# A change to a kernel

A Trainium2 kernel in Tile for eight cores. Each change is traced through the code before it is run; then its result is given, and at the end why.

## The inputs

From the reference program:

~~~python
kernel_name = 'mk_audio_tower_d1_tok_audfeat256_r4_027551'
~~~

The reference program's inputs, by name, type and shape, before any split over the cores:

~~~text
x: bfloat16 [128, 375, 64]
L0_tok_A_log: bfloat16 [3, 64, 64]
L0_tok_D: bfloat16 [3, 64]
L0_tok_W_dbc: bfloat16 [3, 129, 64]
L0_tok_W_dt: bfloat16 [3, 64, 1]
L0_tok_b_dt: bfloat16 [3, 64]
L0_attn_Lambda_re: bfloat16 [64]
L0_attn_Lambda_im: bfloat16 [64]
L0_attn_B: bfloat16 [64, 64, 2]
L0_attn_C: bfloat16 [64, 64, 2]
L0_attn_D: bfloat16 [64]
L0_attn_log_step: bfloat16 [64, 1]
L0_ffn_router_w: bfloat16 [32, 64]
L0_ffn_router_b: bfloat16 [32]
L0_ffn_W1: bfloat16 [32, 64, 16]
L0_ffn_b1: bfloat16 [32, 16]
L0_ffn_W2: bfloat16 [32, 16, 64]
L0_ffn_b2: bfloat16 [32, 64]
~~~

## The kernel

This version passes the check below. Parts that the changes do not touch are left out, as marked.

~~~python
import ml_dtypes
import numpy as np
from concourse import mybir
BF = mybir.dt.bfloat16
F32 = mybir.dt.float32
F16 = mybir.dt.float16
I32 = mybir.dt.int32
ALU = mybir.AluOpType
ACT = mybir.ActivationFunctionType
AX = mybir.AxisListType
STEPS = (372, 186, 93)
# ... lines 12 to 18 stand in the diff
def _consts():
    p = np.arange(128)
    t8, bp = (p // 8) % 8, p % 8
    cols = {}
    cols["ident"] = np.eye(128)
    cols["i2"] = (p[:, None] % 64 == np.arange(64)[None]).astype(float)
    cols["m8t"] = (t8[:, None] == np.arange(8)[None]).astype(float)
    cols["m8"] = (bp[:, None] == np.arange(8)[None]).astype(float)
    h = p // 64
    c = np.arange(64)
    ct, cb, ch = c // 16, (c // 2) % 8, c % 2
    cols["spair"] = 0.5 * ((t8[:, None] // 2 == ct) & (bp[:, None] == cb) & (h[:, None] == ch))
    c = np.arange(128)
    ct, cb, ch = c // 16, (c // 2) % 8, c % 2
# ... lines 33 to 50 left out
def _body(tc, nc, ins, outs, cst, ps):
    V, S, G, T = nc.vector, nc.scalar, nc.gpsimd, nc.tensor
# ... lines 53 to 56 left out
    def K(name, rows=128):
        o, n = off[name]
        return ct[0:rows, o : o + n]
    NXT = 47
# ... lines 61 to 69 left out
        xv = x[:, 0:368, :].rearrange("b (k t) e -> b t k e", t=8)
# ... lines 71 to 91 left out
    G.dma_start(out=ct[:], in_=cd[:, :])
# ... lines 93 to 95 left out
    G.dma_start(out=wd[:], in_=ins["L0_tok_W_dbc"][:, 0:1, :].rearrange("l c e -> c l e"))
    G.dma_start(out=wt[:], in_=ins["L0_tok_W_dt"][:, :, :].rearrange("l e c -> c l e"))
    for h in range(2):
        G.dma_start(out=brow[64 * h : 64 * h + 1, :, :], in_=ins["L0_tok_b_dt"][:, :].unsqueeze(0))
# ... lines 100 to 105 left out
        for i, nm in enumerate(("L0_attn_Lambda_re", "L0_attn_Lambda_im")):
            nc.sync.dma_start(out=prm[64 * h : 64 * h + 64, i : i + 1], in_=ins[nm][:].unsqueeze(1))
        nc.sync.dma_start(out=prm[64 * h : 64 * h + 64, 2:3], in_=ins["L0_attn_log_step"][:, :])
    bt = cst.tile([64, 64, 2], BF, name="bt")
    cc = cst.tile([64, 64, 2], BF, name="cc")
    dd = cst.tile([64, 1], BF, name="dd")
    rw = cst.tile([32, 64], BF, name="rw")
    w1 = cst.tile([65, 512], BF, name="w1")
    w2 = cst.tile([128, 4, 64], BF, name="w2")
    b2w = cst.tile([32, 64], BF, name="b2w")
    rwt = cst.tile([65, 32], BF, name="rwt")
# ... lines 117 to 123 left out
    nc.sync.dma_start(out=w2[:], in_=ins["L0_ffn_W2"][:, :, :].flatten_outer_dims().rearrange("(c p) d -> p c d", p=128))
    nc.sync.dma_start(out=b2w[:], in_=ins["L0_ffn_b2"][:, :])
    ident = K("ident")
    i2 = K("i2")
    def psu():
        return ps.tile([128, 512], F32, name="u", bufs=2)
    def psm():
        return ps.tile([128, 512], F32, name="misc")
    sc = cst.tile([128, 16], F32, name="sc")
    ang = cst.tile([128, 2, 96], F32, name="ang")
# ... lines 134 to 147 stand in the diff
    G.tensor_copy(out=bdf[:], in_=bd[:])
    abf = mp.tile([128, 3, 64], BF, name="abf")
    HS = (slice(0, 64), slice(64, 128))
    S.activation(out=abf[:].rearrange("p l n -> p (l n)"), in_=al[:].rearrange("p l n -> p (l n)"), func=ACT.Exp)
    W = []
    def wu_piece(eng, wu, l, e0, e1):
        eng.tensor_tensor(
            out=wu[:, e0:e1, :],
            in0=abf[:, l, :].unsqueeze(1).to_broadcast([128, e1 - e0, 64]),
            in1=i2[:, e0:e1].unsqueeze(2).to_broadcast([128, e1 - e0, 64]),
            op=ALU.mult,
        )
# ... lines 160 to 183 stand in the diff
    add = sch.add
    E = mybir.EngineType
    groups = [((0, 256, "HA"), (256, 512, "HB")), ((0, 512, "H1"),), ((0, 512, "H2"),)]
    blk = [[dict() for _ in range(n)] for n in nblk]
    mt = [dict(), dict(), dict()]
    xav = [dict(), dict(), dict()]
    stepop = [dict(), dict(), dict()]
    brel = [dict(), dict(), dict()]
    aops = [dict(), dict(), dict()]
    ublk = [[dict() for _ in range((s + UB[l] - 1) // UB[l])] for l, s in enumerate(STEPS)]
    def xload(k0):
        ks = range(k0, min(k0 + 2, NXT))
        n = 64 * len(ks)
        st = {}
        def pe():
            st["p"] = psm()
            for i, k in enumerate(ks):
# ... lines 201 to 209 stand in the diff
    def ufront(l, kb):
        wu, w2b, wbc, dup = W[l]
        ub = UB[l]
# ... lines 213 to 219 stand in the diff
        if kb >= NU[l]:
            war = [stepop[l][ub * (kb - NU[l] + 1) - 2]]
        if kb >= 2:
            war.append(aops[l][kb - 2])
        xdep = [o for k in subs for o in xav[l][k]]
# ... lines 225 to 231 stand in the diff
            B["sp"] = wk.tile([128, 128], F32, name="sp", bufs=3)
            S.activation(out=B["sp"][:, 0:N], in_=B["p"][:, 0:N], func=ACT.Abs)
        def exp_():
            S.activation(out=B["sp"][:, 0:N], in_=B["sp"][:, 0:N], func=ACT.Exp, scale=-1.0)
        def ln_():
            S.activation(out=B["sp"][:, 0:N], in_=B["sp"][:, 0:N], func=ACT.Ln, bias=1.0)
        def dT_():
            B["dT"] = wk.tile([128, N], BF, name=f"dT{l}")
# ... lines 240 to 246 stand in the diff
                T.matmul(B["pu"][HS[1 - i], 0:N], lhsT=i2[hs, :], rhs=B["dT"][hs], start=True, stop=True)
        def dTs_():
            B["dTs"] = wk.tile([128, N], BF, name=f"dTs{l}")
            S.activation(out=B["dTs"][:], in_=B["pu"][:, 0:N], func=ACT.Copy)
        o1 = add("PM", N * 1.03, xdep + war, pe1, vt, acquire="misc", ni=8)
        oa = add("A", 51 + N * 0.834, [o1], abs_, vt)
        oe = add("A", 94 + N * 0.834, [oa], exp_, vt)
        ol = add("A", 94 + N * 0.834, [oe], ln_, vt)
        od = add("V", 68 + N * 1.04, [ol], dT_, vt - 20, release="misc")
        B["dxT_op"] = add("G", 135 + N * 2, [od], dxT_, vt - 20)
# ... lines 257 to 263 left out
        for g in range(ng):
# ... lines 265 to 272 left out
            def ex(g=g):
                S.activation(
                    out=B["a"][:, :, ne * g : ne * g + ne].rearrange("p c e -> p e c"),
                    in_=B[f"u{g}"][:].rearrange("p (e c) -> p e c", e=ne),
                    func=ACT.Exp,
                    scale=-1.0,
                )
            v = vt + sc_ * g / 2
            o = add("PS", 133, [ots] + wuop[l] + ([last] if last else []), lambda f=u1: f(0), v, acquire="u", ni=2 * ne)
            o = add("PS", 133, [o], lambda f=u1: f(ne // 2), v, ni=2 * ne)
            last = o
            ox_ = add("A", 478, [o], ex, v, release="u")
        aops[l][kb] = ox_
    def sfront(l, k):
# ... lines 287 to 293 stand in the diff
        ns = NS[l]
        war = [stepop[l][8 * (k - ns + 1) - 1], brel[l][k - ns]] if k >= ns else []
        c2 = B["c2"] = ct2[l][k % ns]
# ... lines 297 to 312 stand in the diff
                    out=c2[hs, :, :, h],
                    in_=B["p"][hs, 0:64].rearrange("p (t b) -> p t b", b=8),
                    func=ACT.Copy,
                    scale=0.5 if l < 2 else 1.0,
                )
        def cb_():
            junk = wk.tile([128, 64], BF, name="junk")
            B["cb"] = wk.tile([128, 1], F32, name=f"cb{l}")
            V.scalar_tensor_tensor(
                out=junk[:], in0=B["rw"][:, 0, :], scalar=1.0, in1=B["rw"][:, 1, :], op0=ALU.mult, op1=ALU.mult, accum_out=B["cb"][:]
            )
        def Bd_():
            B["Bd"] = wk.tile([128, 8, 64], BF, name=f"Bd{l}", bufs=ns)
            G.tensor_mul(
                out=B["Bd"][:],
                in0=B["rw"][:, 0:1, :].to_broadcast([128, 8, 64]),
                in1=K("m8t").unsqueeze(2).to_broadcast([128, 8, 64]),
            )
        def dxd_():
            B["dxd"] = wk.tile([128, 8, 64], BF, name=f"dxd{l}", bufs=ns)
            G.tensor_mul(
                out=B["dxd"][:],
                in0=B["rw"][:, 2:3, :].to_broadcast([128, 8, 64]),
                in1=K("m8").unsqueeze(2).to_broadcast([128, 8, 64]),
# ... lines 337 to 358 stand in the diff
        vt = sc_ * t + 60 * l
        B = blk[l][k]
        t1 = t + 1
        k1 = t1 // UB[l]
        if t1 >= STEPS[l]:
            return
        mb = MB[l]
        r1 = t1 % UB[l]
        ng = len(groups[l])
        outs_ = []
        for gi, (lo, hi, tag) in enumerate(groups[l]):
            key = (t, gi)
            n = hi - lo
            st = {}
            def outer(lo=lo, hi=hi, tag=tag, st=st):
                st["H"] = H = ps.tile([128, 512], F32, name=tag)
                for hs in HS:
                    T.matmul(
# ... lines 377 to 381 left out
                        skip_group_check=True,
# ... lines 383 to 386 left out
            def mul(lo=lo, hi=hi, st=st, gi=gi):
                if (t1 % 2 == 0 or t1 == 1) and gi == 0:
                    mt[l][t1 // 2] = wk.tile([128, 2, 512], BF, name=f"m{l}", bufs=mb)
# ... lines 390 to 410 left out
        stepop[l][t] = outs_[-1]
    def burst(l, k):
        lo8, hi = 8 * k, min(8 * k + 8, STEPS[l])
        sc_ = 2**l
        vt = sc_ * (hi + 2)
        B = blk[l][k]
        n = 64 if l < 2 else 128
        ops = B["ops"]
        def c():
            y = B["y"] = ps.tile([128, 512], F32, name="y")
            T.matmul(
# ... lines 422 to 427 stand in the diff
                for q in range(4):
                    T.matmul(
                        y[:, co + 4 * q : co + 4 * q + 4],
                        lhsT=mt[l][t // 2][:, t % 2, 128 * q : 128 * q + 128],
                        rhs=B["c2"][:, i, 2 * q : 2 * q + 2, :].rearrange("p a b -> p (a b)"),
                        start=False,
                        stop=t == hi - 1 and q == 3,
# ... lines 435 to 441 stand in the diff
            def ev():
                for h, hs in enumerate(HS):
                    src = B["y"][hs, 0:64].rearrange("p (t q a b) -> p t q a b", q=4, a=2, b=2)[:, 0:nt, :, h, :]
                    dst = xT[l + 1][hs, 32 * k : 32 * k + 8 * nt].rearrange("p (t q b) -> p t q b", q=4, b=2)
                    S.activation(out=dst, in_=src, func=ACT.Copy)
# ... lines 447 to 466 stand in the diff
        S.activation(out=dl, in_=prm[:, 2:3], func=ACT.Exp)
    def trig_r():
        V.tensor_copy(out=sc[:, 0:2], in_=prm[:, 0:2])
        V.tensor_mul(out=thn, in0=lim, in1=dl)
        V.tensor_scalar(out=ang[:, 1, :], in0=K("tt"), scalar1=thn, scalar2=1.0 / (2.0 * np.pi), op0=ALU.mult, op1=ALU.mult)
        V.tensor_scalar(out=ang[:, 0, :], in0=ang[:, 1, :], scalar1=0.25, scalar2=None, op0=ALU.add)
        V.tensor_copy(out=angi[:], in_=ang[:])
        V.tensor_tensor(out=ang[:], in0=ang[:], in1=angi[:], op=ALU.subtract)
    def trig_sin():
        S.activation(out=r_, in_=lre, func=ACT.Exp, scale=dl)
# ... lines 477 to 489 stand in the diff
                if (t + 1) % UB[l] == 0 and t + 1 < STEPS[l]:
# ... lines 491 to 500 stand in the diff
    LAT = {"PM": 250.0, "PS": 250.0, "PC": 250.0, "V": 140.0, "A": 190.0, "G": 190.0}
    SAME = {"PM": 0.0, "PS": 0.0, "PC": 0.0, "V": 70.0, "A": 140.0, "G": 70.0}
    PE = ("PM", "PS", "PC")
    def __init__(self):
        self.ops = []
        self.locks = {"misc": [0.0], "u": [0.0, 0.0], "y": [0.0]}
    def add(self, eng, dur, deps, emit, vt, acquire=None, release=None, ni=0, crit=False):
        o = _Op(eng, dur, deps, emit, vt, acquire, release, len(self.ops), ni)
        o.crit = crit
        self.ops.append(o)
        return o
    def run(self):
        free = {k: 0.0 for k in self.LAT}
        pe, mode, slots, block = 0.0, 0, 0, 0.0
# ... lines 515 to 523 left out
        while left:
# ... lines 525 to 548 left out
            fin = st + o.dur
# ... lines 550 to 565 left out
            if o.release:
                self.locks[o.release].append(fin + self.LAT[o.eng])
            for s in o.succ:
                s.n -= 1
                same = s.eng == o.eng or (s.eng in self.PE and o.eng in self.PE)
                s.ready = max(s.ready, fin + (self.SAME if same else self.LAT)[o.eng])
                if s.n == 0:
                    avail.append(s)
class _Op:
    def __init__(self, eng, dur, deps, emit, vt, acquire, release, idx, ni):
# ... lines 576 to 769 stand in the diff
~~~

## The check

Each version is built for the chip and then run in the instruction-level simulator with its race detector on. The run must end, and the outputs must be finite and agree with the reference within bounds. A version can fail by a data race, a semaphore race, a deadlock, NaN or inf, wrong values, a read of memory that it has not written, or a refusal by the build. The simulator fills memory that was never written with NaN and refuses most reads of bytes that still belong to an earlier tile. Tile gives a tile its slot at its first write; tiles of one tag take their slots in the order in which the code first writes them, while other ready work may be reordered; a deadlock over slots is found when the kernel is built. The race detector takes semaphore waits and drains, with what follows from them, as order. Queue order serves between TensorE's matmuls and transposes, except in the row-tile case below; on another engine it does not order a compute instruction's write after an earlier compute instruction's read, whatever the distance. It also counts as data races, when nothing orders them, two engines on one PSUM bank and 32-partition quadrant, reads included; two matmuls from different row tiles of one tiling mode into one bank and quadrant; and two Pool instructions in which different Q7 cores both read or both write the same 16 partitions, the cores being counted from each operand's start partition. A wait on an engine's compute instruction covers its earlier compute instructions. Most reads of SBUF or PSUM bytes last written under another tensor's name are refused, padding included.

## Change 1, to the kernel above

~~~diff
--- before.py
+++ after.py
@@ -12,7 +12,8 @@
 UB = (16, 8, 8)
 NU = (3, 2, 2)
 NS = (4, 2, 2)
-MB = (8, 6, 6)
+GATE = 60
+MB = (7, 5, 5)
 TWO_PI = 6.2831850
 def input_shard_spec():
     return {"x": (("core_a", "core_b", "hbm"), None, None)}
@@ -134,14 +135,14 @@
     angi = cst.tile([128, 2, 96], I32, name="angi")
     trig = cst.tile([128, 2, 96], F32, name="trig")
     cosT, sinT = trig[:, 0, :], trig[:, 1, :]
-    x3 = cst.tile([128, 12, 128], F32, name="x3")
+    ob = cst.tile([128, 12, 64], BF, name="ob")
     with tc.issue_after(pre0.ins):
         with tc.sbuf_pool(name="wk", bufs=2) as wk, tc.sbuf_pool(name="mp", bufs=1) as mp:
             _main(**{k: v for k, v in locals().items()})
         with tc.sbuf_pool(name="fp", bufs=1, reuse_waits="tile") as fp:
-            _final(tc, nc, ins, outs, fp, ps, V, S, G, T, K, ident, i2, psu, psm, sc, cosT, sinT, bt, cc, dd, rw, rwt, w1, w2, b2w, x3)
+            _gather(tc, nc, outs, fp, ob)
 def _main(tc, nc, ins, outs, mp, wk, ps, V, S, G, T, K, xr, al, wr, wd, wt, bd, brow, prm, ang, angi, bt, cc, dd, rw, w1, w2, b2w, rwt,
-          ident, i2, psu, psm, sc, trig, NXT, x3, **_):
+          ident, i2, psu, psm, sc, trig, NXT, ob, **_):
     lre, lim, dl, r_, thn = (sc[:, i : i + 1] for i in range(5))
     cosT, sinT = trig[:, 0, :], trig[:, 1, :]
     bdf = mp.tile([128, 3], F32, name="bdf")
@@ -160,24 +161,29 @@
     for l in range(3):
         wu = mp.tile([128, 64, 64], BF, name=f"wu{l}")
         wall = mp.tile([128, 192], BF, name=f"wall{l}")
-        dup = mp.tile([128, 64], BF, name=f"dup{l}")
+        dup = mp.tile([128, 128], BF, name=f"dup{l}")
         p = psm()
         for hs in HS:
             T.matmul(p[hs, 0:64], lhsT=wd[:, l, :], rhs=wt[:, l, :], start=True, stop=True)
         for hs in HS:
             T.matmul(p[hs, 64:192], lhsT=wr[:, l, :], rhs=ident, start=True, stop=True)
         V.tensor_copy(out=wall[:], in_=p[:, 0:192])
-        V.tensor_scalar(out=dup[:], in0=i2, scalar1=bdf[:, l : l + 1], scalar2=None, op0=ALU.mult)
+        V.tensor_scalar(
+            out=dup[:].rearrange("p (b e) -> p b e", b=2), in0=i2.unsqueeze(1).to_broadcast([128, 2, 64]),
+            scalar1=bdf[:, l : l + 1], scalar2=0.5 if l < 2 else 1.0, op0=ALU.mult, op1=ALU.mult,
+        )
         if l == 0:
             wu_piece(V, wu, 0, 0, 40)
             wu_piece(G, wu, 0, 40, 64)
         W.append((wu, wall[:, 0:64], wall[:, 64:192], dup))
-    xT = [mp.tile([128, n * 64], BF, name=f"xT{l}") for l, n in enumerate((48, 24, 12))]
-    for l, n in enumerate((376, 186, 93)):
+    xT = [None] + [mp.tile([128, n * 64], BF, name=f"xT{l}") for l, n in ((1, 24), (2, 12))]
+    x0t = {}
+    for l, n in ((1, 186), (2, 93)):
         V.memset(xT[l][:, 8 * n :], 0.0)
     ct2 = [[mp.tile([128, 8, 8, 2], BF, name=f"ct2{l}_{i}") for i in range(NS[l])] for l in range(3)]
+    xd = [[mp.tile([128, 8, 8, 2], BF, name=f"xd{l}_{i}") for i in range(NS[l])] for l in range(3)]
     for l in range(3):
-        for tl in ct2[l]:
+        for tl in ct2[l] + xd[l]:
             V.memset(tl[:], 0.0)
     nblk = [(s + 7) // 8 for s in STEPS]
     sch = Sched()
@@ -201,9 +207,13 @@
                 for hs in HS:
                     T.matmul(st["p"][hs, 64 * i : 64 * i + 64], lhsT=xr[hs, k, :], rhs=i2[hs, :], start=True, stop=True)
         def ev():
-            S.activation(out=xT[0][:, 64 * k0 : 64 * k0 + n], in_=st["p"][:, 0:n], func=ACT.Copy)
+            x0t[k0 // 2] = xt = wk.tile([128, 128], BF, name="xT0", bufs=4)
+            if n < 128:
+                V.memset(xt[:, n:], 0.0)
+            S.activation(out=xt[:, 0:n], in_=st["p"][:, 0:n], func=ACT.Copy)
         vt = 8 * k0 - 40
-        o = add("PM", 66, [], pe, vt, acquire="misc", ni=8)
+        war = [brel[0][k0 - 7]] if k0 >= 8 else []
+        o = add("PM", 66, war, pe, vt, acquire="misc", ni=8)
         o = add("A", 158, [o], ev, vt, release="misc")
         for k in ks:
             xav[0][k] = [o]
@@ -213,7 +223,7 @@
         N = 8 * ub
         sc_ = 2**l
         vt = sc_ * ub * kb - 14
-        xb = xT[l][:, N * kb : N * kb + N]
+        xv = lambda: x0t[kb][:] if l == 0 else xT[l][:, N * kb : N * kb + N]
         B = ublk[l][kb]
         subs = [k for k in range(kb * ub // 8, (kb + 1) * ub // 8) if k < nblk[l]]
         war = []
@@ -225,7 +235,7 @@
         def pe1():
             p = B["p"] = psm()
             for i, hs in enumerate(HS):
-                T.matmul(p[hs, 0:N], lhsT=w2b[hs], rhs=xb[hs], start=True, stop=False, skip_group_check=True)
+                T.matmul(p[hs, 0:N], lhsT=w2b[hs], rhs=xv()[hs], start=True, stop=False, skip_group_check=True)
             for hs in HS:
                 T.matmul(p[hs, 0:N], lhsT=brow[hs, l, :], rhs=K("ones")[hs, 0:N], start=False, stop=True, skip_group_check=True)
         def abs_():
@@ -240,7 +250,7 @@
             V.scalar_tensor_tensor(out=B["dT"][:], in0=B["p"][:, 0:N], scalar=0.0, in1=B["sp"][:, 0:N], op0=ALU.max, op1=ALU.add)
         def dxT_():
             B["dxT"] = wk.tile([128, N], BF, name=f"dxT{l}")
-            G.tensor_mul(out=B["dxT"][:], in0=B["dT"][:], in1=xb)
+            G.tensor_mul(out=B["dxT"][:], in0=B["dT"][:], in1=xv())
         def swap_():
             B["pu"] = psu()
             for i, hs in enumerate(HS):
@@ -287,7 +297,7 @@
         wu, w2b, wbc, dup = W[l]
         sc_ = 2**l
         vt = sc_ * 8 * k - 12
-        xb = xT[l][:, 64 * k : 64 * k + 64]
+        xv = lambda: x0t[k // 2][:, 64 * (k % 2) : 64 * (k % 2) + 64] if l == 0 else xT[l][:, 64 * k : 64 * k + 64]
         B = blk[l][k]
         kb, r = divmod(k, UB[l] // 8)
         U = ublk[l][kb]
@@ -297,16 +307,14 @@
         def pe2():
             p = B["p"] = psm()
             for hs in HS:
-                T.matmul(p[hs, 64:192], lhsT=xb[hs], rhs=wbc[hs, :], start=True, stop=True)
+                T.matmul(p[hs, 64:192], lhsT=xv()[hs], rhs=wbc[hs, :], start=True, stop=True)
             for hs in HS:
                 T.matmul(p[hs, 192:256], lhsT=U["dxT"][hs, 64 * r : 64 * r + 64], rhs=i2[hs, :], start=True, stop=True)
             for hs in HS:
-                T.matmul(p[hs, 256:320], lhsT=xb[hs], rhs=dup[hs], start=True, stop=True)
-            for hs in HS:
-                T.matmul(p[hs, 0:64], lhsT=wbc[hs, 64:128], rhs=xb[hs], start=True, stop=True)
+                T.matmul(p[hs, 0:64], lhsT=wbc[hs, 64:128], rhs=xv()[hs], start=True, stop=True)
         def rw_():
-            B["rw"] = wk.tile([128, 4, 64], BF, name=f"rw{l}", bufs=ns)
-            S.activation(out=B["rw"][:].rearrange("p a e -> p (a e)"), in_=B["p"][:, 64:320], func=ACT.Copy)
+            B["rw"] = wk.tile([128, 3, 64], BF, name=f"rw{l}", bufs=ns)
+            S.activation(out=B["rw"][:].rearrange("p a e -> p (a e)"), in_=B["p"][:, 64:256], func=ACT.Copy)
         def c2_():
             for h, hs in enumerate(HS):
                 S.activation(
@@ -337,22 +345,21 @@
             )
         def w_():
             B["w"] = wk.tile([128, 2, 64], BF, name=f"w{l}", bufs=ns)
-            V.scalar_tensor_tensor(
-                out=B["w"][:],
-                in0=B["rw"][:, 2:3, :].to_broadcast([128, 2, 64]),
-                scalar=B["cb"][:],
-                in1=B["rw"][:, 3:4, :].to_broadcast([128, 2, 64]),
-                op0=ALU.mult,
-                op1=ALU.add,
+            G.tensor_scalar(
+                out=B["w"][:], in0=B["rw"][:, 2:3, :].to_broadcast([128, 2, 64]), scalar1=B["cb"][:], scalar2=None, op0=ALU.mult
             )
-        o1 = add("PM", 170, xav[l][k] + war + [U["dxT_op"]], pe2, vt, acquire="misc", ni=16)
-        orw = add("A", 264, [o1], rw_, vt)
+        def xd_():
+            for h, hs in enumerate(HS):
+                G.tensor_copy(out=xd[l][k % ns][hs, :, :, h], in_=xv()[hs].rearrange("p (t b) -> p t b", b=8))
+        o1 = add("PM", 137, xav[l][k] + war + [U["dxT_op"]], pe2, vt, acquire="misc", ni=12)
+        orw = add("A", 211, [o1], rw_, vt)
         oc = add("A", 160, [o1, orw], c2_, vt, release="misc")
         oB = add("G", 995, [orw], Bd_, vt)
         oD = add("G", 995, [orw], dxd_, vt)
         ocb = add("V", 135, [orw], cb_, vt + 10)
-        ow = add("V", 196, [ocb], w_, vt + 10)
-        B["ops"] = dict(Bd=oB, dxd=oD, w=ow, c2=oc)
+        ow = add("G", 500, [ocb], w_, vt + 10)
+        ox = add("G", 352, xav[l][k] + war, xd_, vt + 10)
+        B["ops"] = dict(Bd=oB, dxd=oD, w=ow, c2=oc, xd=ox)
     def steps(l, t):
         k, i = divmod(t, 8)
         sc_ = 2**l
@@ -422,6 +429,10 @@
                 y[:, 0:n], lhsT=B["w"][:].rearrange("p a e -> p (a e)"), rhs=K("spair" if l < 2 else "sfull"),
                 start=True, stop=False, skip_group_check=True,
             )
+            xz, dup = xd[l][k % NS[l]], W[l][3]
+            for s in range(2 if l < 2 else 1):
+                rhs = xz[:, s::2, :, :] if l < 2 else xz[:]
+                T.matmul(y[:, 0:n].rearrange("p (t b h) -> p t b h", b=8, h=2), lhsT=dup[:], rhs=rhs, start=False, stop=False, skip_group_check=True)
             for t in range(max(lo8, 1), hi):
                 i = t % 8
                 co = 16 * (i // 2 if l < 2 else i)
@@ -435,7 +446,7 @@
                         skip_group_check=True,
                     )
         ts = [t for t in range(max(lo8, 1), hi)]
-        o = add("PC", 40 + 108 * len(ts), [ops["w"], ops["c2"]] + [stepop[l][t - 1] for t in ts[-1:]], c, vt, acquire="y", ni=2 + 8 * len(ts))
+        o = add("PC", 110 + 108 * len(ts), [ops["w"], ops["c2"], ops["xd"]] + [stepop[l][t - 1] for t in ts[-1:]], c, vt, acquire="y", ni=6 + 8 * len(ts))
         nt = hi - lo8
         if l < 2:
             nt //= 2
@@ -447,20 +458,13 @@
             o = add("A", 156, [o], ev, vt, release="y")
             xav[l + 1].setdefault(k // 2, []).append(o)
         else:
-            parts = []
-            for h in range(2):
-                t0 = lo8
-                while t0 < hi:
-                    tg = t0 // 12
-                    t1 = min(hi, 12 * tg + 12)
-                    parts.append((h, t0, t1, tg))
-                    t0 = t1
             def ev():
-                for h, t0, t1, tg in parts:
-                    src = B["y"][HS[h], 0:128].rearrange("p (t q a b) -> p t q a b", q=4, a=2, b=2)[:, t0 - lo8 : t1 - lo8, :, h, :]
-                    dst = x3[HS[h], t0 - 12 * tg : t1 - 12 * tg, :].rearrange("p j (g b q a) -> p j q a b g", b=2, q=4, a=2)[:, :, :, h, :, tg]
+                for h in range(2):
+                    src = B["y"][HS[h], 0:128].rearrange("p (t q a b) -> p t q a b", q=4, a=2, b=2)[:, 0:nt, :, h, :]
+                    dst = x3[HS[h], k % 4, 0:nt, :].rearrange("p t (b q a) -> p t q a b", b=2, q=4)[:, :, :, h, :]
                     S.activation(out=dst, in_=src, func=ACT.Copy)
-            o = add("A", 84 * len(parts), [o], ev, vt, release="y")
+            o = add("A", 210, [o] + ([rop[k - 4]] if k >= 4 else []), ev, vt, release="y")
+            chunk(k, o)
         brel[l][k] = o
     lre, lim, dl, r_, thn = (sc[:, i : i + 1] for i in range(5))
     def trig_dl():
@@ -477,13 +481,286 @@
         S.activation(out=trig[:], in_=ang[:], func=ACT.Sin, scale=TWO_PI)
         S.preload_act_table_set("natural_log_exp_and_others")
     wuop = [[], [], []]
-    for k0 in range(0, NXT, 2):
-        xload(k0)
+    F = {}
+    rop = {}
+    scans, fins = {}, {}
+    carry = {}
+    def ft(name, shape, dt=F32, bufs=1):
+        return wk.tile(shape, dt, name=name, bufs=bufs)
+    x3 = mp.tile([128, 4, 8, 16], F32, name="x3")
+    xnT2 = [mp.tile([65, 128], BF, name=f"xnT{i}") for i in range(2)]
+    rm = mp.tile([128, 16, 8], F32, name="rm")
+    i2f = mp.tile([128, 64], F32, name="i2f")
+    bw = mp.tile([64, 2, 128], BF, name="bw")
+    cw = mp.tile([128, 2, 64], BF, name="cw")
+    dg = mp.tile([64, 64], BF, name="dg")
+    df = mp.tile([64, 1], F32, name="df")
+    bb = mp.tile([64, 4, 64], BF, name="bb")
+    ccat = mp.tile([64, 2, 2, 64], BF, name="ccat")
+    for i in range(2):
+        V.memset(xnT2[i][64:65, :], 1.0)
+    G.memset(x3[:], 0.0)
+    V.tensor_copy(out=i2f[:], in_=i2)
+    eps = sc[:, 12:13]
+    V.memset(eps, 1e-5)
+    def s5_weights(dep):
+        lre, lim, dl, r_, thn = (sc[:, i : i + 1] for i in range(5))
+        nre, nim, inv, fre, fim, t0, t1 = (sc[0:64, i : i + 1] for i in range(5, 12))
+        lr, li, rr = lre[0:64], lim[0:64], r_[0:64]
+        c1, s1 = cosT[0:64, 1:2], sinT[0:64, 1:2]
+        br, bi = bt[:, :, 0], bt[:, :, 1]
+        st = {}
+        def g1():
+            G.tensor_mul(out=nre, in0=rr, in1=c1)
+            G.tensor_scalar(out=nre, in0=nre, scalar1=-1.0, scalar2=None, op0=ALU.add)
+            G.tensor_mul(out=nim, in0=rr, in1=s1)
+            G.tensor_mul(out=t0, in0=lr, in1=lr)
+            G.tensor_mul(out=t1, in0=li, in1=li)
+            G.tensor_add(out=t0, in0=t0, in1=t1)
+        def v1():
+            V.reciprocal(out=inv, in_=t0)
+        def g2():
+            G.tensor_mul(out=fre, in0=nre, in1=lr)
+            G.tensor_mul(out=t0, in0=nim, in1=li)
+            G.tensor_add(out=fre, in0=fre, in1=t0)
+            G.tensor_mul(out=fre, in0=fre, in1=inv)
+            G.tensor_mul(out=fim, in0=nim, in1=lr)
+            G.tensor_mul(out=t0, in0=nre, in1=li)
+            G.tensor_sub(out=fim, in0=fim, in1=t0)
+            G.tensor_mul(out=fim, in0=fim, in1=inv)
+        def g3():
+            b0 = ft("ta", [128, 128], bufs=2)
+            b1 = ft("tb", [128, 128], bufs=2)
+            bf = [b0[0:64, 0:64], b0[0:64, 64:128], b1[0:64, 0:64], b1[0:64, 64:128]]
+            G.tensor_scalar(out=bf[0], in0=br, scalar1=fre, scalar2=None, op0=ALU.mult)
+            G.tensor_scalar(out=bf[1], in0=bi, scalar1=fim, scalar2=None, op0=ALU.mult)
+            G.tensor_scalar(out=bf[2], in0=bi, scalar1=fre, scalar2=None, op0=ALU.mult)
+            G.tensor_scalar(out=bf[3], in0=br, scalar1=fim, scalar2=None, op0=ALU.mult)
+            G.tensor_sub(out=bb[:, 0, :], in0=bf[0], in1=bf[1])
+            G.tensor_add(out=bb[:, 1, :], in0=bf[2], in1=bf[3])
+            G.tensor_copy(out=bb[:, 2, :], in_=bb[:, 1, :])
+            G.tensor_sub(out=bb[:, 3, :], in0=bf[1], in1=bf[0])
+        def g4():
+            for i, (j, f) in enumerate(((0, 2.0), (1, -2.0), (1, -2.0), (0, -2.0))):
+                G.tensor_scalar(out=ccat[:, i // 2, i % 2, :], in0=cc[:, :, j], scalar1=f, scalar2=None, op0=ALU.mult)
+            G.tensor_copy(out=df[:], in_=dd[:])
+            G.tensor_scalar(out=dg[:], in0=ident[0:64, 0:64], scalar1=df[:], scalar2=None, op0=ALU.mult)
+        def g5():
+            G.tensor_scalar(out=rm[:].rearrange("p b t -> p (b t)"), in0=ident[:, 0:1].to_broadcast([128, 128]), scalar1=0.0, scalar2=r_, op0=ALU.mult, op1=ALU.add)
+            G.memset(rm[:, :, 0:1], 0.0)
+        def pe():
+            p = st["p"] = yb()
+            for i in range(4):
+                T.matmul(p[0:64, 64 * i : 64 * i + 64], lhsT=bb[:, i, :], rhs=ident[0:64, 0:64], start=True, stop=True)
+        def pe2():
+            p = st["p"]
+            for i in range(2):
+                T.matmul(p[:, 256 + 64 * i : 320 + 64 * i], lhsT=ccat[:, i, :, :].rearrange("p a b -> p (a b)"), rhs=ident[0:64, 0:64], start=True, stop=True)
+            T.matmul(p[0:64, 384:416], lhsT=rw[:], rhs=ident[0:32, 0:32], start=True, stop=True)
+        def cp():
+            p = st["p"]
+            S.activation(out=bw[:].rearrange("p a b -> p (a b)"), in_=p[0:64, 0:256], func=ACT.Copy)
+            S.activation(out=cw[:].rearrange("p a b -> p (a b)"), in_=p[:, 256:384], func=ACT.Copy)
+            S.activation(out=rwt[0:64, :], in_=p[0:64, 384:416], func=ACT.Copy)
+        o = add("G", 900, [dep], g1, 50)
+        o = add("V", 90, [o], v1, 50)
+        o = add("G", 1200, [o], g2, 52)
+        o = add("G", 2200, [o], g3, 52)
+        o = add("G", 2000, [o], g4, 52)
+        o5 = add("G", 500, [o], g5, 52)
+        o = add("PC", 250, [o], pe, 52, acquire="y", ni=8)
+        o = add("PC", 250, [o], pe2, 52, ni=6)
+        o = add("A", 600, [o], cp, 52, release="y")
+        return [o, o5]
+    def yb():
+        return ps.tile([128, 512], F32, name="y")
+    def chunk(k, evop):
+        C = {}
+        vt = 2000 + k
+        c2b = 2
+        LK = ("y", "misc", "u")[k % 3]
+        bank = (yb, psm, psu)[k % 3]
+        def ln(src, dst_name):
+            def bn():
+                C["st"] = ft("lnst", [128, 6], bufs=2)
+                C["mv"] = ft("lnmv", [128, 2], bufs=2)
+                V.bn_stats(out=C["st"][:], in_=C[src][:])
+                V.bn_aggr(out=C["mv"][:], in_=C["st"][:])
+            def lnl():
+                C["rs"] = ft("lnrs", [128, 1], bufs=2)
+                S.activation(out=C["rs"][:], in_=C["mv"][:, 1:2], func=ACT.Ln, bias=eps)
+            def lne():
+                S.activation(out=C["rs"][:], in_=C["rs"][:], func=ACT.Exp, scale=-0.5)
+            def ap():
+                C[dst_name] = ft(dst_name, [128, 64], BF, c2b)
+                V.tensor_scalar(out=C[dst_name][:], in0=C[src][:], scalar1=C["mv"][:, 0:1], scalar2=C["rs"][:], op0=ALU.subtract, op1=ALU.mult)
+            return bn, lnl, lne, ap
+        def seq(o, ops):
+            for eng, dur, fn, kw in ops:
+                o = add(eng, dur, o if isinstance(o, list) else [o], fn, vt, **kw)
+            return o
+        def R():
+            C["p"] = bank()
+            T.matmul(C["p"][:, 0:64], lhsT=x3[:, k % 4, :, :].rearrange("p t b -> p (t b)"), rhs=i2f[:], start=True, stop=True)
+        def Rc():
+            C["R"] = ft("Rk", [128, 64], bufs=c2b)
+            S.activation(out=C["R"][:], in_=C["p"][:, 0:64], func=ACT.Copy)
+        o = rop[k] = add("PC", 400, [evop, stepop[0][GATE]] + ([fins[k - 2]] if k >= 2 else []), R, vt, acquire=LK, ni=2)
+        o = add("A", 104, [o], Rc, vt, release=LK)
+        l1, l2, l3, l4 = ln("R", "un")
+        def tr():
+            C["p"] = bank()
+            T.matmul(C["p"][0:64, 0:128], lhsT=C["un"][:], rhs=ident, start=True, stop=True)
+        def trc():
+            C["uT"] = ft("uT", [64, 128], BF, c2b)
+            S.activation(out=C["uT"][:], in_=C["p"][0:64, 0:128], func=ACT.Copy)
+        def Bu():
+            C["p"] = bank()
+            for i in range(2):
+                T.matmul(C["p"][:, 128 * i : 128 * i + 128], lhsT=bw[:, i, :], rhs=C["uT"][:], start=True, stop=True)
+        def tab(tb_):
+            return tb_[:, 8 * k : 8 * k + 8]
+        def rot():
+            C["ta"] = ft("ta", [128, 128], bufs=2)
+            C["tb"] = ft("tb", [128, 128], bufs=2)
+            for i, (nm, tb_) in enumerate((("ta", cosT), ("tb", sinT))):
+                V.tensor_tensor(
+                    out=C[nm][:].rearrange("p (b t) -> p t b", t=8),
+                    in0=C["p"][:, 128 * i : 128 * i + 128].rearrange("p (t b) -> p t b", b=16),
+                    in1=tab(tb_).unsqueeze(2).to_broadcast([128, 8, 16]),
+                    op=ALU.mult,
+                )
+        def zadd():
+            C["zin"] = ft("zin", [128, 16, 8])
+            V.tensor_tensor(out=C["zin"][:].rearrange("p b t -> p (b t)"), in0=C["ta"][:], in1=C["tb"][:], op=ALU.add)
+            if k:
+                V.scalar_tensor_tensor(
+                    out=C["zin"][:, :, 0], in0=carry["z"][:, :, 7], scalar=sc[:, 3:4], in1=C["zin"][:, :, 0], op0=ALU.mult, op1=ALU.add
+                )
+        def scan():
+            C["z"] = carry["z"] = ft("z", [128, 16, 8], bufs=2)
+            fl = lambda t_: t_[:].rearrange("p b t -> p (b t)")
+            V.tensor_tensor_scan(out=fl(C["z"]), data0=fl(rm), data1=fl(C["zin"]), initial=0.0, op0=ALU.mult, op1=ALU.add)
+        def wab(nm, tb_, eng):
+            def f():
+                C[nm] = ft(nm, [128, 128], BF, c2b)
+                eng.tensor_tensor(
+                    out=C[nm][:].rearrange("p (t b) -> p b t", b=16),
+                    in0=C["z"][:],
+                    in1=tab(tb_).unsqueeze(1).to_broadcast([128, 16, 8]),
+                    op=ALU.mult,
+                )
+            return f
+        def X4p():
+            C["p"] = bank()
+            o_ = C["p"][:, 0:64]
+            T.matmul(o_, lhsT=C["uT"][:], rhs=dg[:], start=True, stop=False)
+            T.matmul(o_, lhsT=C["wa"][:], rhs=cw[:, 0, :], start=False, stop=False)
+            T.matmul(o_, lhsT=C["wb"][:], rhs=cw[:, 1, :], start=False, stop=True)
+        def X4():
+            C["X4"] = ft("X4", [128, 64], bufs=c2b)
+            V.tensor_tensor(out=C["X4"][:], in0=C["p"][:, 0:64], in1=C["R"][:], op=ALU.add)
+        o = seq(
+            o,
+            [
+                ("V", 220, l1, {}),
+                ("A", 95, l2, {}),
+                ("A", 95, l3, {}),
+                ("V", 160, l4, {}),
+                ("PC", 66, tr, dict(acquire=LK, ni=2)),
+                ("A", 158, trc, dict(release=LK)),
+            ],
+        )
+        o = seq(
+            [o] + F["w"],
+            [
+                ("PC", 132, Bu, dict(acquire=LK, ni=4)),
+                ("V", 400, rot, dict(release=LK)),
+            ],
+        )
+        o = seq([o] + ([scans[k - 1]] if k else []), [("V", 280, zadd, {}), ("V", 330, scan, {})])
+        scans[k] = o
+        oa = add("V", 200, [o], wab("wa", cosT, V), vt)
+        ob_ = add("G", 400, [o], wab("wb", sinT, G), vt)
+        o = add("PC", 100, [oa, ob_], X4p, vt, acquire=LK, ni=6)
+        o = add("V", 133, [o], X4, vt, release=LK)
+        m1, m2, m3, m4 = ln("X4", "xn")
+        def tr2():
+            C["p"] = bank()
+            T.matmul(C["p"][0:64, 0:128], lhsT=C["xn"][:], rhs=ident, start=True, stop=True)
+        def tr2c():
+            S.activation(out=xnT2[k % 2][0:64, :], in_=C["p"][0:64, 0:128], func=ACT.Copy)
+        def lgp():
+            C["p"] = bank()
+            T.matmul(C["p"][:, 0:32], lhsT=xnT2[k % 2][:], rhs=rwt[:], start=True, stop=True)
+        def route():
+            lg = C["p"][:, 0:32]
+            C["mx"] = ft("mx", [128, 2], bufs=2)
+            eq = ft("eq", [128, 32], BF, 2)
+            V.tensor_reduce(out=C["mx"][:, 0:1], in_=lg, axis=AX.X, op=ALU.max)
+            V.scalar_tensor_tensor(out=eq[:], in0=lg, scalar=C["mx"][:, 0:1], in1=K("nio"), op0=ALU.is_equal, op1=ALU.mult)
+            C["eq"] = eq
+        def route2():
+            V.tensor_reduce(out=C["mx"][:, 1:2], in_=C["eq"][:], axis=AX.X, op=ALU.max)
+            C["noh"] = ft("noh", [128, 32], BF, c2b)
+            V.tensor_scalar(out=C["noh"][:], in0=K("nio"), scalar1=C["mx"][:, 1:2], scalar2=None, op0=ALU.not_equal)
+        def tr3():
+            C["p"] = bank()
+            T.matmul(C["p"][0:32, 0:128], lhsT=C["noh"][:], rhs=ident, start=True, stop=True)
+        def tr3c():
+            C["nohT"] = ft("nohT", [32, 128], BF, c2b)
+            C["ohT"] = ft("ohT", [32, 128], BF, c2b)
+            S.activation(out=C["nohT"][:], in_=C["p"][0:32, 0:128], func=ACT.Copy)
+            S.activation(out=C["ohT"][:], in_=C["p"][0:32, 0:128], func=ACT.Identity, scale=-1.0, bias=1.0)
+        def hp():
+            C["p"] = bank()
+            for q in range(4):
+                o_ = C["p"][:, 128 * q : 128 * q + 128]
+                T.matmul(o_, lhsT=w1[:, 128 * q : 128 * q + 128], rhs=xnT2[k % 2][:], start=True, stop=False)
+                T.matmul(o_, lhsT=K("ec", 32)[:, 128 * q : 128 * q + 128], rhs=C["nohT"][:], start=False, stop=True)
+        def relu():
+            C["h"] = ft("hT", [128, 512], BF, c2b)
+            S.activation(out=C["h"][:], in_=C["p"][:], func=ACT.Relu)
+        def outp():
+            C["p"] = bank()
+            o_ = C["p"][:, 0:64]
+            T.matmul(o_, lhsT=C["ohT"][:], rhs=b2w[:], start=True, stop=False)
+            for q in range(4):
+                T.matmul(o_, lhsT=C["h"][:, 128 * q : 128 * q + 128], rhs=w2[:, q, :], start=False, stop=q == 3)
+        def fin():
+            V.scalar_tensor_tensor(out=ob[:, k, :], in0=C["p"][:, 0:64], scalar=0.0, in1=C["X4"][:], op0=ALU.max, op1=ALU.add)
+        fins[k] = seq(
+            o,
+            [
+                ("V", 220, m1, {}),
+                ("A", 95, m2, {}),
+                ("A", 95, m3, {}),
+                ("V", 160, m4, {}),
+                ("PC", 66, tr2, dict(acquire=LK, ni=2)),
+                ("A", 158, tr2c, dict(release=LK)),
+                ("PC", 30, lgp, dict(acquire=LK, ni=2)),
+                ("V", 200, route, dict(release=LK)),
+                ("V", 170, route2, {}),
+                ("PC", 66, tr3, dict(acquire=LK, ni=2)),
+                ("A", 320, tr3c, dict(release=LK)),
+                ("PC", 530, hp, dict(acquire=LK, ni=16)),
+                ("A", 478, relu, dict(release=LK)),
+                ("PC", 170, outp, dict(acquire=LK, ni=10)),
+                ("V", 135, fin, dict(release=LK)),
+            ],
+        )
     for l in range(3):
+        if l == 1:
+            o = add("A", 150, [stepop[0][40]], trig_dl, 40)
+            o = add("V", 1000, [o], trig_r, 40)
+            F["w"] = s5_weights(add("A", 3000, [o], trig_sin, 40))
         if l:
             for e0 in range(0, 64, 16):
                 fn = lambda l=l, e0=e0: wu_piece(G, W[l][0], l, e0, e0 + 16)
                 wuop[l].append(add("G", 1800, [stepop[0][12 * l - 12]], fn, 20 * l - 20))
+        if l == 0:
+            for k0 in (0, 2, 4, 6):
+                xload(k0)
         ufront(l, 0)
         for k in range(nblk[l]):
             for t in range(8 * k, min(8 * k + 8, STEPS[l])):
@@ -491,10 +768,8 @@
                     ufront(l, (t + 1) // UB[l])
                 steps(l, t)
             burst(l, k)
-    o = add("A", 150, [stepop[0][40]], trig_dl, 40)
-    o = add("V", 1000, [o], trig_r, 40)
-    add("A", 3000, [o], trig_sin, 40)
-    add("G", 1308, [stepop[0][14]], lambda: G.memset(x3[:], 0.0), 6)
+            if l == 0 and k % 2 and k + 7 < NXT:
+                xload(k + 7)
     with tc.manual_schedule(engines={E.PE, E.DVE, E.Activation, E.Pool}):
         sch.run()
 class Sched:
@@ -576,194 +851,19 @@
         self.eng, self.dur, self.deps, self.emit, self.vt = eng, dur, deps, emit, vt
         self.acquire, self.release, self.idx, self.ni = acquire, release, idx, ni
         self.succ, self.ready, self.n = [], 0.0, 0
-def _final(tc, nc, ins, outs, fp, ps, V, S, G, T, K, ident, i2, psu, psm, sc, cosT, sinT, bt, cc, dd, rw, rwt, w1, w2, b2w, x3):
-    lre, lim, dl, r_, thn = (sc[:, i : i + 1] for i in range(5))
-    nre, nim, inv, fre, fim, t0, t1 = (sc[0:64, i : i + 1] for i in range(5, 12))
-    eps = sc[:, 12:13]
-    V.memset(eps, 1e-5)
-    lr, li, rr = lre[0:64], lim[0:64], r_[0:64]
-    c1, s1 = cosT[0:64, 1:2], sinT[0:64, 1:2]
-    G.tensor_mul(out=nre, in0=rr, in1=c1)
-    G.tensor_scalar(out=nre, in0=nre, scalar1=-1.0, scalar2=None, op0=ALU.add)
-    G.tensor_mul(out=nim, in0=rr, in1=s1)
-    G.tensor_mul(out=t0, in0=lr, in1=lr)
-    G.tensor_mul(out=t1, in0=li, in1=li)
-    G.tensor_add(out=t0, in0=t0, in1=t1)
-    V.reciprocal(out=inv, in_=t0)
-    G.tensor_mul(out=fre, in0=nre, in1=lr)
-    G.tensor_mul(out=t0, in0=nim, in1=li)
-    G.tensor_add(out=fre, in0=fre, in1=t0)
-    G.tensor_mul(out=fre, in0=fre, in1=inv)
-    G.tensor_mul(out=fim, in0=nim, in1=lr)
-    G.tensor_mul(out=t0, in0=nre, in1=li)
-    G.tensor_sub(out=fim, in0=fim, in1=t0)
-    G.tensor_mul(out=fim, in0=fim, in1=inv)
-    bb = fp.tile([64, 4, 64], BF, name="bb")
-    bf = fp.tile([64, 4, 64], F32, name="bf")
-    br, bi = bt[:, :, 0], bt[:, :, 1]
-    G.tensor_scalar(out=bf[:, 0, :], in0=br, scalar1=fre, scalar2=None, op0=ALU.mult)
-    G.tensor_scalar(out=bf[:, 1, :], in0=bi, scalar1=fim, scalar2=None, op0=ALU.mult)
-    G.tensor_scalar(out=bf[:, 2, :], in0=bi, scalar1=fre, scalar2=None, op0=ALU.mult)
-    G.tensor_scalar(out=bf[:, 3, :], in0=br, scalar1=fim, scalar2=None, op0=ALU.mult)
-    G.tensor_sub(out=bb[:, 0, :], in0=bf[:, 0, :], in1=bf[:, 1, :])
-    G.tensor_add(out=bb[:, 1, :], in0=bf[:, 2, :], in1=bf[:, 3, :])
-    G.tensor_copy(out=bb[:, 2, :], in_=bb[:, 1, :])
-    G.tensor_sub(out=bb[:, 3, :], in0=bf[:, 1, :], in1=bf[:, 0, :])
-    p = psm()
-    for i in range(4):
-        T.matmul(p[0:64, 64 * i : 64 * i + 64], lhsT=bb[:, i, :], rhs=ident[0:64, 0:64], start=True, stop=True)
-    bw = fp.tile([64, 2, 128], BF, name="bw")
-    S.activation(out=bw[:].rearrange("p a b -> p (a b)"), in_=p[0:64, 0:256], func=ACT.Copy)
-    ccat = fp.tile([64, 2, 2, 64], BF, name="ccat")
-    for i, (j, f) in enumerate(((0, 2.0), (1, -2.0), (1, -2.0), (0, -2.0))):
-        G.tensor_scalar(out=ccat[:, i // 2, i % 2, :], in0=cc[:, :, j], scalar1=f, scalar2=None, op0=ALU.mult)
-    p = psm()
-    for i in range(2):
-        T.matmul(p[:, 64 * i : 64 * i + 64], lhsT=ccat[:, i, :, :].rearrange("p a b -> p (a b)"), rhs=ident[0:64, 0:64], start=True, stop=True)
-    T.matmul(p[0:64, 128:160], lhsT=rw[:], rhs=ident[0:32, 0:32], start=True, stop=True)
-    cw = fp.tile([128, 2, 64], BF, name="cw")
-    S.activation(out=cw[:].rearrange("p a b -> p (a b)"), in_=p[:, 0:128], func=ACT.Copy)
-    S.activation(out=rwt[0:64, :], in_=p[0:64, 128:160], func=ACT.Copy)
-    dg = fp.tile([64, 64], BF, name="dg")
-    df = fp.tile([64, 1], F32, name="df")
-    G.tensor_copy(out=df[:], in_=dd[:])
-    G.tensor_scalar(out=dg[:], in0=ident[0:64, 0:64], scalar1=df[:], scalar2=None, op0=ALU.mult)
-    rm = fp.tile([128, 16, 96], F32, name="rm")
-    G.tensor_scalar(out=rm[:].rearrange("p b t -> p (b t)"), in0=K("ident")[:, 0:1].to_broadcast([128, 1536]), scalar1=0.0, scalar2=r_, op0=ALU.mult, op1=ALU.add)
-    G.memset(rm[:, :, 0:1], 0.0)
-    i2f = fp.tile([128, 64], F32, name="i2f")
-    G.tensor_copy(out=i2f[:], in_=i2)
-    R = fp.tile([128, 12, 64], F32, name="R")
-    for j0, j1 in ((0, 8), (8, 12)):
-        p = psu()
-        for j in range(j0, j1):
-            T.matmul(p[:, 64 * (j - j0) : 64 * (j - j0) + 64], lhsT=x3[:, j, :], rhs=i2f[:], start=True, stop=True)
-        V.tensor_copy(out=R[:, j0:j1, :], in_=p[:, 0 : 64 * (j1 - j0)].rearrange("p (j e) -> p j e", e=64))
-    def layernorm(src, dst):
-        s = fp.tile([128, 12], F32, name="lns")
-        V.tensor_reduce(out=s[:], in_=src, axis=AX.X, op=ALU.add)
-        V.tensor_scalar(out=s[:], in0=s[:], scalar1=1.0 / 64, scalar2=None, op0=ALU.mult)
-        xc = fp.tile([128, 12, 64], F32, name="lnxc", bufs=1)
-        V.tensor_tensor(out=xc[:], in0=src, in1=s[:].unsqueeze(2).to_broadcast([128, 12, 64]), op=ALU.subtract)
-        sq = fp.tile([128, 12, 64], F32, name="lnsq", bufs=1)
-        S.activation(out=sq[:], in_=xc[:], func=ACT.Square)
-        v = fp.tile([128, 12], F32, name="lnv")
-        V.tensor_reduce(out=v[:], in_=sq[:], axis=AX.X, op=ALU.add)
-        S.activation(out=v[:], in_=v[:], func=ACT.Ln, scale=1.0 / 64, bias=eps)
-        S.activation(out=v[:], in_=v[:], func=ACT.Exp, scale=-0.5)
-        V.tensor_tensor(out=dst, in0=xc[:], in1=v[:].unsqueeze(2).to_broadcast([128, 12, 64]), op=ALU.mult)
-    def transpose_rows(src, dst):
-        for c in range(3):
-            p = psu()
-            for j in range(4):
-                T.matmul(p[0:64, 128 * j : 128 * j + 128], lhsT=src[:, 4 * c + j, :], rhs=ident, start=True, stop=True)
-            S.activation(out=dst[0:64, 4 * c : 4 * c + 4, :].rearrange("p a b -> p (a b)"), in_=p[0:64, :], func=ACT.Copy)
-    un = fp.tile([128, 12, 64], BF, name="un")
-    layernorm(R[:], un[:])
-    uT = fp.tile([64, 12, 128], BF, name="uT")
-    transpose_rows(un, uT)
-    zin = fp.tile([128, 16, 8, 12], F32, name="zin")
-    for c in range(3):
-        pa = ps.tile([128, 512], F32, name="HA")
-        pb = ps.tile([128, 512], F32, name="HB")
-        rhs = uT[:, 4 * c : 4 * c + 4, :].rearrange("p a b -> p (a b)")
-        T.matmul(pa[:], lhsT=bw[:, 0, :], rhs=rhs, start=True, stop=True)
-        T.matmul(pb[:], lhsT=bw[:, 1, :], rhs=rhs, start=True, stop=True)
-        ta = fp.tile([128, 4, 8, 16], F32, name="ta", bufs=1)
-        tb = fp.tile([128, 4, 8, 16], F32, name="tb", bufs=1)
-        def tv(tab):
-            return tab.rearrange("p (g j) -> p j g", j=12)[:, 4 * c : 4 * c + 4, :].unsqueeze(3).to_broadcast([128, 4, 8, 16])
-        V.tensor_tensor(out=ta[:], in0=pa[:].rearrange("p (j g b) -> p j g b", j=4, b=16), in1=tv(cosT), op=ALU.mult)
-        V.tensor_tensor(out=tb[:], in0=pb[:].rearrange("p (j g b) -> p j g b", j=4, b=16), in1=tv(sinT), op=ALU.mult)
-        G.tensor_add(
-            out=zin[:, :, :, 4 * c : 4 * c + 4].rearrange("p b g j -> p j g b"),
-            in0=ta[:],
-            in1=tb[:],
-        )
-    z = fp.tile([128, 16, 96], F32, name="z")
-    V.tensor_tensor_scan(
-        out=z[:].rearrange("p b t -> p (b t)"), data0=rm[:].rearrange("p b t -> p (b t)"),
-        data1=zin[:].rearrange("p b g j -> p (b g j)"), initial=0.0, op0=ALU.mult, op1=ALU.add,
-    )
-    wa = fp.tile([128, 12, 128], BF, name="wa")
-    wb = fp.tile([128, 12, 128], BF, name="wb")
-    for wt_, tab, eng in ((wa, cosT, V), (wb, sinT, G)):
-        eng.tensor_tensor(
-            out=wt_[:].rearrange("p j (g b) -> p b g j", b=16),
-            in0=z[:].rearrange("p b (g j) -> p b g j", j=12),
-            in1=tab.rearrange("p (g j) -> p g j", j=12).unsqueeze(1).to_broadcast([128, 16, 8, 12]),
-            op=ALU.mult,
-        )
-    X4 = fp.tile([128, 12, 64], F32, name="X4")
-    for j0, j1 in ((0, 8), (8, 12)):
-        p = psu()
-        for j in range(j0, j1):
-            o = p[:, 64 * (j - j0) : 64 * (j - j0) + 64]
-            T.matmul(o, lhsT=uT[:, j, :], rhs=dg[:], start=True, stop=False)
-            T.matmul(o, lhsT=wa[:, j, :], rhs=cw[:, 0, :], start=False, stop=False)
-            T.matmul(o, lhsT=wb[:, j, :], rhs=cw[:, 1, :], start=False, stop=True)
-        V.tensor_tensor(out=X4[:, j0:j1, :], in0=p[:, 0 : 64 * (j1 - j0)].rearrange("p (j e) -> p j e", e=64), in1=R[:, j0:j1, :], op=ALU.add)
-    xn = fp.tile([128, 12, 64], BF, name="xn")
-    layernorm(X4[:], xn[:])
-    xnT = fp.tile([65, 12, 128], BF, name="xnT")
-    G.memset(xnT[64:65, :, :], 1.0)
-    transpose_rows(xn, xnT)
-    lg = psm()
-    for j in range(12):
-        T.matmul(lg[:, 32 * j : 32 * j + 32], lhsT=xnT[:, j, :], rhs=rwt[:], start=True, stop=True)
-    lgv = lg[:, 0:384].rearrange("p (j k) -> p j k", k=32)
-    mx = fp.tile([128, 12], F32, name="mx")
-    V.tensor_reduce(out=mx[:], in_=lgv, axis=AX.X, op=ALU.max)
-    eq = fp.tile([128, 12, 32], BF, name="eq")
-    V.tensor_tensor(out=eq[:], in0=lgv, in1=mx[:].unsqueeze(2).to_broadcast([128, 12, 32]), op=ALU.is_equal)
-    nio = K("nio").unsqueeze(1).to_broadcast([128, 12, 32])
-    V.tensor_tensor(out=eq[:], in0=eq[:], in1=nio, op=ALU.mult)
-    mi = fp.tile([128, 12], F32, name="mi")
-    V.tensor_reduce(out=mi[:], in_=eq[:], axis=AX.X, op=ALU.max)
-    noh = fp.tile([128, 12, 32], BF, name="noh")
-    V.tensor_tensor(out=noh[:], in0=nio, in1=mi[:].unsqueeze(2).to_broadcast([128, 12, 32]), op=ALU.not_equal)
-    nohT = fp.tile([32, 12, 128], BF, name="nohT")
-    ohT = fp.tile([32, 12, 128], BF, name="ohT")
-    for c in range(3):
-        p = psu()
-        for j in range(4):
-            T.matmul(p[0:32, 128 * j : 128 * j + 128], lhsT=noh[:, 4 * c + j, :], rhs=ident, start=True, stop=True)
-        f = lambda tl: tl[:, 4 * c : 4 * c + 4, :].rearrange("p a b -> p (a b)")
-        S.activation(out=f(nohT), in_=p[0:32, :], func=ACT.Copy)
-        V.tensor_scalar(out=f(ohT), in0=p[0:32, :], scalar1=-1.0, scalar2=1.0, op0=ALU.mult, op1=ALU.add)
-    hT = fp.tile([128, 4, 1536], BF, name="hT")
-    ob = fp.tile([128, 12, 64], BF, name="ob")
-    tags = ("HA", "HB", "H1", "H2")
-    for c in range(3):
-        for q in range(4):
-            p = ps.tile([128, 512], F32, name=tags[q])
-            T.matmul(p[:], lhsT=w1[:, 128 * q : 128 * q + 128], rhs=xnT[:, 4 * c : 4 * c + 4, :].rearrange("p a b -> p (a b)"), start=True, stop=False)
-            T.matmul(p[:], lhsT=K("ec", 32)[:, 128 * q : 128 * q + 128], rhs=nohT[:, 4 * c : 4 * c + 4, :].rearrange("p a b -> p (a b)"), start=False, stop=True)
-            d = hT[:, q, 512 * c : 512 * c + 512]
-            if q % 2:
-                V.tensor_scalar(out=d, in0=p[:], scalar1=0.0, scalar2=None, op0=ALU.max)
-            else:
-                S.activation(out=d, in_=p[:], func=ACT.Relu)
-        p = psu()
-        for j in range(4):
-            o = p[:, 64 * j : 64 * j + 64]
-            jj = 4 * c + j
-            T.matmul(o, lhsT=ohT[:, jj, :], rhs=b2w[:], start=True, stop=False)
-            for q in range(4):
-                T.matmul(o, lhsT=hT[:, q, 128 * jj : 128 * jj + 128], rhs=w2[:, q, :], start=False, stop=q == 3)
-        V.scalar_tensor_tensor(
-            out=ob[:, 4 * c : 4 * c + 4, :], in0=p[:, 0:256].rearrange("p (j e) -> p j e", e=64), scalar=0.0,
-            in1=X4[:, 4 * c : 4 * c + 4, :], op0=ALU.max, op1=ALU.add,
-        )
-    every = fp.tile([128, 8, 768], BF, name="every")
-    obf = ob[:].rearrange("p j e -> p (j e)")
-    with tc.collective(replica_groups=[list(range(8))], shared_outs=[every[:]], sems=1) as ccx:
-        (recv,) = ccx.sems
-        inc = ccx.remote_dma_broadcast_einops(every[:], obf, remote_sem=recv, repeat="R p f -> S p R f")
-        ccx.wait_inc(recv, 16, acquire=[every[:]])
+def _gather(tc, nc, outs, fp, ob):
     out = outs[0]
+    ea = fp.tile([128, 8, 704], BF, name="ea")
+    eb = fp.tile([128, 8, 64], BF, name="eb")
+    with tc.collective(replica_groups=[list(range(8))], shared_outs=[ea[:], eb[:]], sems=2) as ccx:
+        ra, rb = ccx.sems
+        ccx.remote_dma_broadcast_einops(ea[:], ob[:, 0:11, :].rearrange("p k e -> p (k e)"), remote_sem=ra, repeat="R p f -> S p R f")
+        ccx.remote_dma_broadcast_einops(eb[:], ob[:, 11, :], remote_sem=rb, repeat="R p f -> S p R f")
+        ccx.wait_inc(ra, 16, acquire=[ea[:]])
+        ccx.wait_inc(rb, 16, acquire=[eb[:]])
     for r in range(8):
         eng = nc.sync if r % 2 else nc.scalar
-        dst = out[16 * r : 16 * r + 16, :, :].rearrange("b t e -> b (t e)")
-        eng.dma_start(out=dst[:, 0 : 84 * 64].rearrange("b (g f) -> g b f", f=768), in_=every[0:112, r, :])
-        eng.dma_start(out=dst[:, 84 * 64 : 93 * 64], in_=every[112:128, r, 0:576])
+        dst = out[16 * r : 16 * r + 16, 0:88, :].rearrange("b (k t) e -> t b k e", t=8)
+        for t in range(8):
+            eng.dma_start(out=dst[t], in_=ea[16 * t : 16 * t + 16, r, :].rearrange("p (k e) -> p k e", e=64))
+        eng.dma_start(out=out[16 * r : 16 * r + 16, 88:93, :].rearrange("b t e -> t b e"), in_=eb[0:80, r, :])
~~~

### Trace

1. Hunks in order.
 - Constants: `MB` goes to (7,5,5) and `GATE=60` is new.
 - Setup: `x3` leaves `cst`, `ob` enters it; `_final` is replaced by `_gather`.
 - `dup` becomes [128,128], scaled by 0.5 or 1.0. `xT[0]` becomes rolling `xT0` tiles with bufs=4. New zeroed `xd` tiles appear.
 - `xload`: new `war`, and a memset of the tail.
 - `ufront`/`sfront`: `xv` lambdas. `pe2` loses the dup matmuls and `rw` has 3 rows. `w_` moves to Pool, and `xd_` is a new Pool copy.
 - `burst`: dup matmuls into `y`; the layer-2 evacuation goes to `x3[.., k % 4]` and then calls `chunk`.
 - `s5_weights` and `chunk`: the former tail, per 8 steps, on locks y/misc/u.
 - `_gather`: two broadcasts, two semaphores, new output DMAs.

2. Rolling `xT0`. Loads 0, 2, 4, 6 are added first. Later `xload(k + 7)` runs at odd k: k=1 gives 8, k=21 gives 28, k=39 gives 46, and k=41 gives 48, which fails `< NXT`. Tiles 0..23 therefore all exist, and `ufront(0,23)` reads tile 23. At k0=46, n is 64 and `V.memset(xt[:, n:], 0.0)` fills the other half, so no unwritten byte is read.

3. Can slot reuse deadlock? Tile k0//2 takes the slot of blocks k0-8 and k0-7. `brel[0][k0 - 7]` is already set, since k0=8 needs brel[0][1] and `burst(0,1)` has run. It follows that burst's `ops["xd"]`, `ops["w"]` and `ops["c2"]`. The projections and `dxT` lie behind these, and so does block k0-8, by its own burst on the shared `y` lock. Every reader of the old tile is emitted before the new write.

4. D term. Before, `w` held cb·dxT + D·x and was then multiplied by `spair` (0.5) or `sfull`. Now y[(b,e),(t,b,h)] gains the sum over p of dup[p,·]·xd[p,t,b,h]. Only half h is nonzero in column h, because V zeroes `xd` and `xd_` writes `[hs, :, :, h]`. For l<2, s=0 and s=1 each take 4 of 8 steps at 0.5: [4,8,2] = 64 columns. Layer 2 gives [8,8,2] = 128. `spair` uses column 16t+2b+h, the same order. The w matmul has `start=True` over 0:n and the dup ones `start=False`, so they accumulate. All are K=128, so no row tiles differ.

5. `xd_` on Pool with start partition 64. The second copy uses cores counted from partition 64, while `Bd_`, `dxd_` and `dxT_` are full width, so cores 4 to 7 serve those partitions there. Could neighbours count as a race? The Trainium skill, in its GPSIMD reference, says consecutive Pool instructions are no barrier between cores, and a wait is needed. The printed lines contain no explicit wait; semaphores are generated by Tile from dependencies. The destination `xd` bytes are touched by no full-width Pool instruction, but `dxT_` reads the same x bytes. In the earlier version `G.memset(xnT[64:65, :, :], 1.0)` also started at 64 beside full-width Pool work. No printed line settles this, so it stays an open risk.

6. `w_`: SBUF operands, an fp32 [128,1] scalar, bf16 output: legal on Pool. Its cb comes from V and is covered by `[ocb]`.

7. `MB`. Layer 1 or 2 block k reads m tiles up to 4k+3, and step 8k+7 starts tile 4k+4. Five slots hold 4k..4k+4, and tile 4k+5 needs burst k. Burst k depends only on `stepop[t-1]` with t=8k+7, so no cycle arises. With 7 slots for layer 0 there is more room. The line that carries `mb` into the dependencies is left out.

8. Layer-2 evacuation. Destination column b·8+q·2+h, source (t,q,a=h,b): the old mapping without g. `x3` is zeroed, so `i2f` sums the two halves correctly. `rop[k-4]` protects slot k%4. At k=11, nt=5; t=5..7 keep finite values of chunk 7, which come after the real steps in each scan and are never output.

9. Can the `y` lock cycle? Burst (2,4) acquires y, then its evacuation needs `rop[0]`, which also acquires y. If rop[0] were still pending, the two would block each other. rop[0] is available after burst (2,0) and step 60 of layer 0; burst (2,4) comes at vt 4·42=168. Over a hundred layer-0 steps lie between. Later, rop[2] needs fins[0], and burst 6 comes at vt 232. The estimated lengths of a chunk sum to a few microseconds, so the order holds comfortably, though by schedule rather than by an edge.

10. `chunk` tiles. Most C tiles have two buffers and chunk k+2 waits for `fins[k]`. `zin` has one, but zadd k follows scan k-1. `z` has two: scan k follows fins[k-2], so both wab reads of z[k-2] are emitted. `lnmv` is used twice per chunk; each live span is one short V-A-A-V chain and chunk k+2 waits for `fins[k]`, so a slot is free. `ta`/`tb` in `g3` precede chunks through `F["w"]`.

11. Scan maths. `rm` is r with 0 at t=0, and zin at t=0 receives r·z_prev[7]. This equals the long scan. Tables 8k..8k+7 reach 95 of 96. `bn_stats`/`bn_aggr` give mean and variance, and eps is set before the schedule.

12. PSUM in the tail. Each acquire has one release and no op holds two locks. `hp` uses 4×128 columns = one bank, each group closed before the next start. `s5` uses columns 0:416, and each region is written on the rows that are read. `tr3c` uses immediate bias 1.0, a form already used for Ln.

13. Space: −5 KiB for xT0, −6 KiB for three m slots, −4 KiB net for x3; `xd` adds 2 KiB, chunk and weight tiles about 13 KiB, `ob` 1.5 KiB. Growth is small and the total cannot be formed.

14. `_gather`. Partition = 16t+b. `ea[16t:16t+16, r]` viewed (k e) goes to out[b, 8k+t]; `eb[0:80]` gives t=0..4 for 88..92. Each broadcast has its own semaphore and its 16, with `acquire` on its own tile. The destination's split first dim against flat partitions matches the form of the old `g b f` store.

15. Weighing: data layout, sums, slots and waits close. The riskiest new access is the `xd_` Pool copy at partition 64, where only Tile's generated waits could settle the core question; its data order is closed by `ops["xd"]`. The y lock against `rop[k-4]` is next, closed by distance. The forecast is a pass, with a data race as the main alternative.

Verdict before the run: it passes the check (chance of passing: 62 in 100).

### Result

The version passed the check.

## Why change 1 passed

A near version deadlocked:

~~~text
concourse.bass_interp.DeadlockException: Deadlock detected!
Tile misc_7535 (needed by I-7536, InstMatmult from kernel.py::310) is waiting for a slot of tag 'misc' (without tag= or offset=, a tile's tag is its name) of pool 'ps' (bufs=1); all of that tag's slots are held by misc_7521.
If the tiles on a line above must be live at the same time, raise bufs= for their tag or give some of them another tag.
Core 0, ins I-7537, InstMatmult from kernel.py::310 deadlocked waiting for instruction I-7536, InstMatmult from kernel.py::310 to start in instruction I-7537
[cut]
~~~

From that version to this one:

~~~diff
--- before.py
+++ after.py
@@ -13,5 +13,5 @@
 NU = (3, 2, 2)
 NS = (4, 2, 2)
-GATE = 100
+GATE = 60
 MB = (7, 5, 5)
 TWO_PI = 6.2831850
@@ -579,5 +579,5 @@
         vt = 2000 + k
         c2b = 2
-        LK = ("y","u")[k % len(("y","u"))]
+        LK = ("y", "misc", "u")[k % 3]
         bank = (yb, psm, psu)[k % 3]
         def ln(src, dst_name):
~~~

The weak place is PSUM slot ownership in `chunk`. The message gives tag `misc` of pool `ps` `bufs=1`, and the scheduler's own locks (`"misc": [0.0]`) must stand for that slot. This holds only if the lock taken belongs to the bank written. In this version `LK = ("y", "misc", "u")[k % 3]` and `bank = (yb, psm, psu)[k % 3]` use the same index, so every `psm()` tile of a chunk lies between an acquire and a release of `misc`.

The near version took `("y","u")[k % len(("y","u"))]` but kept the three-way bank. Chunk 1 then held lock `u` while writing a `misc` tile, and chunk 4 held `y` while doing so. The projections in `ufront`, `sfront` and `xload` could take the `misc` lock at the same time. The instructions' order is fixed by `sch.run()` under `manual_schedule`, so a matmul that needs the slot could be placed ahead of work that frees it.

The message agrees: misc_7535, needed by I-7536, waits while misc_7521 holds the only slot. Line 310 is the first matmul of `pe2` in `sfront`, so the waiting tile is a projection's. The message does not name the code that holds misc_7521; projections exclude each other by the `misc` lock, which leaves a chunk tile written under another lock. `GATE` also differs, but it only moves the dependency on `stepop[0][GATE]`; it is unlikely to be the cause, and changing it alone was not run. The deciding rule comes from the message and the code.

The trace in hindsight. The forecast was right, but the deciding comparison is missing. Step 12 checks that "Each acquire has one release" and never compares `LK` with `bank`, so it would have passed the near version too.

Step 7 is false in "Burst k depends only on `stepop[t-1]`": the line also lists `ops["w"]`, `ops["c2"]`, `ops["xd"]` and takes lock `y`.

Step 3 orders block k0-8 before the new write "by its own burst on the shared `y` lock". A lock keeps two owners apart and does not order them, and no printed edge puts burst k0-8, which alone waits for that block's `xd_`, before burst k0-7.

Step 9 rests on estimated times, and step 7 partly on the left-out `mb` lines. Step 5 stayed open; the run settles that the checker reports no race at the `xd_` copies and no deadlock at `rop[k - 4]`. It settles nothing about the chip.

To carry over. When a hand-written scheduler guards single-slot PSUM tags with named locks, check for each index value that the lock acquired names the same tag as the tile written, as well as that acquires and releases pair up.
